# A change to a kernel

A Trainium2 kernel in raw Bass. Each change is traced through the code before it is run; then its result is given, and at the end why.

## The inputs

The reference program's inputs, by name, type and shape:

~~~text
x: float32 [8, 128, 512]
itok_B_2_6: int32 [8]
itok_Bx16_0_63: int32 [8, 16]
itok_B_207_1644: int32 [8]
condB_codebook: float32 [8]
itok_B_3_7: int32 [8]
L0_cond_W_gate: float32 [1376, 512]
L0_cond_W_up: float32 [1376, 512]
L0_cond_W_down: float32 [512, 1376]
L0_cond_A_gate: float32 [1, 16, 16, 512]
L0_cond_B_gate: float32 [1, 16, 1376, 16]
L0_cond_A_up: float32 [1, 16, 16, 512]
L0_cond_B_up: float32 [1, 16, 1376, 16]
L0_cond_A_down: float32 [1, 16, 16, 1376]
L0_cond_B_down: float32 [1, 16, 512, 16]
L1_cond_Wq: float32 [4096, 512]
L1_cond_Wk: float32 [1024, 512]
L1_cond_Wv: float32 [1024, 512]
L1_cond_Wo: float32 [512, 4096]
L1_cond_q_norm_w: float32 [128]
L1_cond_k_norm_w: float32 [128]
L1_cond_k_cache: float32 [64, 32, 8, 128]
L1_cond_v_cache: float32 [64, 32, 8, 128]
L2_cond_weight: float32 [512, 512]
L2_cond_scale_log: float32 [512, 4, 1]
L2_cond_lora_A: float32 [64, 512]
L2_cond_lora_B: float32 [512, 64]
L3_cond_weight: float32 [8, 512, 512]
~~~

## The kernel

This version passes the check below. Parts that the changes do not touch are left out, as marked.

~~~python
from contextlib import ExitStack
import numpy as np
import concourse.bass as bass
from concourse import mybir
F32 = mybir.dt.float32
F32R = mybir.dt.float32r
BF16 = mybir.dt.bfloat16
I32 = mybir.dt.int32
ALU = mybir.AluOpType
ACT = mybir.ActivationFunctionType
AX_X = mybir.AxisListType.X
P = 128
B, T, HID = 8, 128, 512
C = HID // P
F = 1376
FC = 11
FTAIL = F - (FC - 1) * P
RANK = 16
HALF = 4
HT = HALF * T
LR = HALF * RANK
D, HQ, HK = 128, 32, 8
REP = HQ // HK
NPP, PSIZE = 16, 32
L = NPP * PSIZE
LC = L // P
KEYS = L + T
KC = KEYS // P
SPLIT = KEYS // 2
QW = REP * D
QKV = QW + 2 * D
DEPTH = 4
UNITS = HK * B
LORA2 = 64
NCODE = 8
EPS = 1e-06
SCALE = 1.0 / float(np.sqrt(D))
NEG = -1e30
TWO_PI = 6.283185307179586
PI_A = 6.28125
PI_B = float(np.float32(TWO_PI - PI_A).view(np.uint32) & np.uint32(0xFFFFF000))
PI_B = float(np.uint32(PI_B).view(np.float32))
PI_C = float(np.float32(TWO_PI - PI_A - PI_B))
ROUND = 12582912.0
PI_IN = 3.1415925
LOWEST = -3.0e38
class Unit:
    def __init__(self, turn, k):
        self.turn, self.k = turn, k
    def __add__(self, n):
        return Unit(self.turn, self.k + n)
    def exists(self):
        return self.turn is not None or 0 <= self.k < UNITS
    def back(self, n):
        return self.turn is not None or self.k >= n
    def new_head(self):
        return self.k % B == 0 and self.exists() and (self.turn is not None or self.k > 0)
    @property
    def seq(self):
        return self.k % B
    @property
    def head(self):
        return self.k // B if self.turn is None else self.turn + self.k // B
    def count(self, per, n):
        return self.k * per + n if self.turn is None else self.turn * (B * per) + (self.k * per + n)
    def heads(self, per, n):
        return (self.k // B) * per + n if self.turn is None else self.turn * per + ((self.k // B) * per + n)
def run_steps(engine, step):
    for k in range(DEPTH):
        step(Unit(None, k))
    with engine.Fori(0, HK - 1) as turn:
        for k in range(DEPTH, DEPTH + B):
            step(Unit(turn, k))
    for k in range(UNITS - B + DEPTH, UNITS + DEPTH - 1):
        step(Unit(None, k))
def staged(u, kind, c):
    n = c // 2 + 1 + (2 if kind == "out" else 0)
    return u.heads(4 * 16, 16 * n)
def p_slot(u, h):
    return 2 * (u.k % 2) + h if h < 2 else 2 + h
def rows(m):
    return P if m < FC - 1 else FTAIL
def cond_resid_kernel(nc, ins, out):
    ctx = ExitStack()
    with ctx:
        def dram(name, shape):
            return nc.dram_tensor(name, shape, F32, kind="Internal").ap()
        def sem(name):
            return ctx.enter_context(nc.semaphore(name))
        def keep(name, shape, dt=F32):
            return ctx.enter_context(nc.sbuf_tensor(name, shape, dt))
# ... lines 92 to 94 left out
        sc0 = ctx.enter_context(nc.psum_tensor("sc0", [P, 2, 512], F32))
        sc1 = ctx.enter_context(nc.psum_tensor("sc1", [P, 2, 512], F32))
        ring0 = ctx.enter_context(nc.psum_tensor("ring0", [P, 512], F32))
        ring1 = ctx.enter_context(nc.psum_tensor("ring1", [P, 512], F32))
        o_ps = ctx.enter_context(nc.psum_tensor("o_ps", [P, 512], F32))
        proj_ps = ctx.enter_context(nc.psum_tensor("proj_ps", [P, 512], F32))
        score_ps = [sc0, sc1]
        ring = [ring0, ring1]
        gate_ps = [sc0[:, 0, :], sc0[:, 1, :]]
# ... lines 104 to 110 left out
        idx = keep("idx", [1, B * NPP + 2 * B], I32)
        l0 = ExitStack()
        def l0_sb(name, shape, dt=F32):
            return l0.enter_context(nc.sbuf_tensor(name, shape, dt))
        wg = l0_sb("wg", [P, C, F])
        wu = l0_sb("wu", [P, C, F])
        xT0 = l0_sb("xT0", [P, C, HT])
        lbg = l0_sb("lbg", [LR, F])
        lbu = l0_sb("lbu", [LR, F])
# ... lines 120 to 127 left out
        e_sb = l0_sb("e_sb", [P, 2, HT])
        r_sb = l0_sb("r_sb", [P, HT])
# ... lines 130 to 139 left out
        def l1_sb(name, shape, dt=F32):
            return l1.enter_context(nc.sbuf_tensor(name, shape, dt))
# ... lines 142 to 173 left out
        top = l1_sb("top", [P, 8])
        bias = l1_sb("bias", [P, 8])
        total = l1_sb("total", [P, 8])
        inv = l1_sb("inv", [P, 8])
        l1.close()
        l2 = ExitStack()
        def l2_sb(name, shape, dt=F32):
            return l2.enter_context(nc.sbuf_tensor(name, shape, dt))
        w2 = l2_sb("w2", [P, C, HID])
        w3 = l2_sb("w3", [P, 2, C, HID])
        x2T = l2_sb("x2T", [P, 2, C, T])
        x3T = l2_sb("x3T", [P, 2, C, T])
        l2.close()
        names = """idx_in x_in xT_in xT_in2 lbg_in2 lbu_in2 lad_in lbg_in lbu_in lbd_in wd_in l2_in code_in nw_in len_in
        ident_set iota_set blk_set const_set w2_put w2_in w2_ready delta delta_copied scale_exp w2_loaded
        t_gate t_up tb_gate tb_up gate_up exp_g inv_g gated act_set t_down tb_down down x1_added
        step_done ang_ready sin_ready rope_ready mask_ready x1T x1h x1l wqkv_h wqkv_l wo_h wo_l
        q_done kv_done q_copied k_copied q_sq k_sq q_ss k_ss q_var k_var q_pow k_pow
        qcos qsin qrope kcos ksin ksum krope kcT qT knT kch qh knh kcl ql knl
        score max_begun topped biased exped inverted normed_v normed_s pt pth ptl pv
        vh_set vl_set vnh_set vnl_set oh ol y y_added
        x2T_done x2T_copied l2_done x3_added x3T_done x3T_copied l3_done x4_added stored""".split()
        S = {n: sem(n) for n in names}
        w_in = [sem(f"w_in_{n}") for n in range(8)]
        lag_in = [sem(f"lag_in_{n}") for n in range(2)]
# ... lines 199 to 205 left out
        FQ = F // 4
        @block.sync
        def _(sp):
            def load(dst, src, s):
                sp.dma_start(dst, src).then_inc(s, 16)
            load(idx[:, 0:B * NPP], ins["pages"].rearrange("(a b) n -> a (b n)", a=1), S["idx_in"])
            load(idx[:, B * NPP:B * NPP + B], ins["ad0"].rearrange("(a b) -> a b", a=1), S["idx_in"])
            load(idx[:, B * NPP + B:], ins["ad3"].rearrange("(a b) -> a b", a=1), S["idx_in"])
            load(xT0[:, :, :], ins["xT"][:, :, 0:HT], S["xT_in"])
            sp.wait_ge(S["idx_in"], 48)
            def adapter(b):
                return sp.value_load(idx[0:1, B * NPP + b:B * NPP + b + 1], min_val=0, max_val=15)
            def lora_gate_up(hf):
                for j in range(HALF):
                    r = slice(j * RANK, (j + 1) * RANK)
                    a = adapter(hf * HALF + j)
                    load(lag[:, hf, :, r], ins["AgT"][bass.ds(a, 1), :, :, :].rearrange("a p c r -> (a p) c r"), lag_in[hf])
                    load(lau[:, hf, :, r], ins["AuT"][bass.ds(a, 1), :, :, :].rearrange("a p c r -> (a p) c r"), lau_in[hf])
                    if hf == 0:
                        load(lbg[r, :], ins["BgT"][bass.ds(a, 1), :, :].rearrange("a r f -> (a r) f"), S["lbg_in"])
                        load(lbu[r, :], ins["BuT"][bass.ds(a, 1), :, :].rearrange("a r f -> (a r) f"), S["lbu_in"])
            def piece(n):
                load(wg[:, :, n * FQ:(n + 1) * FQ], ins["WgT"][:, :, n * FQ:(n + 1) * FQ], w_in[2 * n])
                load(wu[:, :, n * FQ:(n + 1) * FQ], ins["WuT"][:, :, n * FQ:(n + 1) * FQ], w_in[2 * n + 1])
# ... lines 230 to 251 left out
            def of_head(pages, u):
                v = pages[u.seq, :, :, :].rearrange("(c p) h d -> p c (h d)", p=P)
                return v[:, :, bass.ds(u.head * D, D)]
            def load_k(u):
                if u.turn is None and u.k < B or u.turn is not None:
                    sp.wait_ge(page_in[u.seq], 2 * NPP * 16)
                if u.turn is not None or u.k >= 1:
                    sp.wait_ge(S["kcT"], u.count(1, 0))
                sp.dma_start(k_raw[:, :, :], of_head(k_pages, u)).then_inc(k_load, 16)
            def load_v(u):
                if u.turn is not None or u.k >= 1:
                    sp.wait_ge(S["vl_set"], u.count(1, 0))
                sp.dma_start(v_raw[:, :, :], of_head(v_pages, u)).then_inc(v_load, 16)
            def load_wqkv(u, c):
                sp.dma_start(stage[:, c % 2, :],
                             ins["Wqkv"][bass.ds(u.head, 1), :, c, :].rearrange("a p n -> (a p) n")
                             ).then_inc(stage_in[c % 2], 16)
            def load_wo(u, h):
                sp.dma_start(stage[:, h % 2, 0:HID],
                             ins["WoT"][bass.ds(u.head, 1), :, h, :].rearrange("a p n -> (a p) n")
                             ).then_inc(stage_in[h % 2], 16)
            first = Unit(None, 0)
            sp.wait_ge(S["down"], B)
            sp.wait_ge(S["w2_put"], 16 * C)
            for c in range(2):
# ... lines 277 to 282 left out
            for h in range(REP):
                sp.wait_ge(S["wqkv_l" if h < 2 else "wo_l"], h + 3 if h < 2 else h - 1)
                load_wo(first, h)
            def load_out(u, h):
                if u.new_head():
                    if h < 2:
                        sp.wait_ge(S["wqkv_l"], u.heads(C, h + 3))
                    else:
                        sp.wait_ge(S["wo_l"], u.heads(REP, h - 1))
                    load_wo(u, h)
            def load_in(u, c):
                if u.new_head():
                    if c < 2:
                        sp.wait_ge(S["wo_l"], (u + -1).heads(REP, c + 3))
                    else:
                        sp.wait_ge(S["wqkv_l"], u.heads(C, c - 1))
                    load_wqkv(u, c)
# ... lines 300 to 325 left out
        def _(pool):
# ... lines 327 to 329 left out
            pool.affine_select(out=ident[:, :], in_=ident[:, :], compare_op=ALU.not_equal, fill=1.0,
                               base=0, pattern=[[-1, P]], channel_multiplier=1).then_inc(S["ident_set"], 1)
            v = blk[:, :].rearrange("p (j t) -> p j t", j=HALF)
            pool.wait_ge(S["blk_set"], 1)
            pool.affine_select(out=v, in_=v, compare_op=ALU.is_ge, fill=0.0, base=0,
                               pattern=[[-RANK, HALF], [0, T]], channel_multiplier=1).then_inc(S["blk_set"], 1)
            pool.wait_ge(S["blk_set"], 2)
            pool.affine_select(out=v, in_=v, compare_op=ALU.is_ge, fill=0.0, base=RANK - 1,
                               pattern=[[RANK, HALF], [0, T]], channel_multiplier=-1).then_inc(S["blk_set"], 1)
            pool.memset(half_neg[:, :], -0.5).then_inc(S["const_set"], 1)
            pool.iota(pos_i[:, :], pattern=[[0, B]], base=0, channel_multiplier=1).then_inc(S["iota_set"], 1)
            pool.iota(key_i[:, :], pattern=[[1, L]], base=0, channel_multiplier=0).then_inc(S["iota_set"], 1)
            pool.dma_start(small[:, 0:NCODE], ins["code"].partition_broadcast(P)).then_inc(S["code_in"], 16)
            pool.dma_start(len_i[:, :], ins["lens"].partition_broadcast(P)).then_inc(S["len_in"], 16)
            pool.dma_start(nw[:, 0, :], ins["qw"].partition_broadcast(P)).then_inc(S["nw_in"], 16)
            pool.dma_start(nw[:, 1, :], ins["kw"].partition_broadcast(P)).then_inc(S["nw_in"], 16)
            pool.dma_start(nw[:, 2, 0:D // 2], ins["inv_freq"].partition_broadcast(P)).then_inc(S["nw_in"], 16)
            pool.dma_start(l2b[:, :], ins["lbT"]).then_inc(S["l2_in"], 16)
            pool.dma_start(l2a[:, :], ins["la"]).then_inc(S["l2_in"], 16)
            pool.wait_ge(S["gate_up"], 2 * FC)
            pool.dma_start(xT0[:, :, :], ins["xT"][:, :, HT:]).then_inc(S["xT_in2"], 16)
            pool.wait_ge(S["idx_in"], 48)
            for j in range(HALF):
                r = slice(j * RANK, (j + 1) * RANK)
                n = B * NPP + HALF + j
                a = pool.value_load(idx[0:1, n:n + 1], min_val=0, max_val=15)
                pool.dma_start(lbg[r, :], ins["BgT"][bass.ds(a, 1), :, :].rearrange("a r f -> (a r) f")).then_inc(S["lbg_in2"], 16)
                pool.dma_start(lbu[r, :], ins["BuT"][bass.ds(a, 1), :, :].rearrange("a r f -> (a r) f")).then_inc(S["lbu_in2"], 16)
            pool.wait_ge(S["rope_ready"], 4)
            pool.wait_ge(S["mask_ready"], 1)
            for g in range(C):
                if g:
                    pool.wait_ge(S["w2_put"], 16 * g)
                pool.dma_start(prep[:, 0, :], ins["W2T"][:, g, :]).then_inc(S["w2_in"], 16)
                pool.dma_start(prep[:, 1, :], ins["slT"][g, :].partition_broadcast(P)).then_inc(S["w2_in"], 16)
                pool.wait_ge(S["w2_ready"], g + 1)
                pool.dma_start(w2_dram[:, g, :], prep[:, 0, :]).then_inc(S["w2_put"], 16)
            def split_v(u):
                if not u.exists():
                    return
                pool.wait_ge(S["vh_set"], u.count(1, 1))
                pool.tensor_tensor(vl[:, u.k % 2, :, :], v_raw[:, :, :], vh[:, u.k % 2, :, :].bitcast(F32), ALU.subtract
                                   ).then_inc(S["vl_set"], 1)
            def turn_and_norm(u):
# ... lines 374 to 385 left out
                pool.wait_ge(S["qcos"], u.count(1, 1))
                pool.tensor_tensor(q_cos[:, :], q_cos[:, :], q_sin[:, :], ALU.add).then_inc(S["qrope"], 1)
                pool.wait_ge(S["k_copied"], u.count(1, 1))
                if u.back(1):
# ... lines 390 to 404 left out
            def step(u):
                turn_and_norm(u)
                split_v(u + -1)
# ... lines 408 to 410 left out
        def _(act_e):
            act_e.wait_ge(S["ang_ready"], 2)
            for n in range(2):
                act_e.activation(prep[:, 4 + n, :], prep[:, 2 + n, :], ACT.Sin).then_inc(S["sin_ready"], 1)
            def group_scale(g):
                act_e.wait_ge(S["delta"], g + 1)
                if g:
                    act_e.wait_ge(S["w2_ready"], g)
                act_e.activation(prep[:, 2, :], ring[1][:, :], ACT.Copy).then_inc(S["delta_copied"], 1)
                act_e.wait_ge(S["w2_in"], 32 * (g + 1))
                act_e.activation(prep[:, 1, :], prep[:, 1, :], ACT.Exp).then_inc(S["scale_exp"], 1)
            for hf in range(2):
                for m in range(FC):
                    n = hf * FC + m
                    act_e.wait_ge(S["gate_up"], 2 * n + 1)
                    if n >= 2:
                        act_e.wait_ge(S["act_set"], n - 1)
                    act_e.activation(e_sb[0:rows(m), n % 2, :], gate_ps[n % 2][0:rows(m), :], ACT.Exp,
                                     scale=-1.0).then_inc(S["exp_g"], 1)
                if hf == 0:
                    for g in range(C):
                        group_scale(g)
            for b in range(B):
                act_e.wait_ge(S["x1T"], b + 1)
                act_e.activation(xh[:, b, :, :], ring[b % 2][:, :].rearrange("p (c t) -> p c t", c=C),
                                 ACT.Copy).then_inc(S["x1h"], 1)
            def split_wqkv(u, c):
                if c == 0 and u.back(1):
                    act_e.wait_ge(S["kv_done"], u.count(1, 0))
                act_e.wait_ge(stage_in[c % 2], staged(u, "in", c))
                act_e.activation(wh[:, c, :], stage[:, c % 2, :], ACT.Copy).then_inc(S["wqkv_h"], 1)
            def split_wo(u, h):
                if h == 0 and u.back(1):
                    act_e.wait_ge(S["y"], u.count(1, 0))
                act_e.wait_ge(stage_in[h % 2], staged(u, "out", h))
                act_e.activation(woh[:, h, :], stage[:, h % 2, 0:HID], ACT.Copy).then_inc(S["wo_h"], 1)
            def new_wqkv(u, c):
                if u.new_head():
                    split_wqkv(u, c)
            def new_wo(u, h):
                if u.new_head():
                    split_wo(u, h)
            def exp(u, h):
                if not u.exists():
                    return
                act_e.wait_ge(S["biased"], u.count(REP, h + 1))
                if h == 0 and u.back(1):
                    act_e.wait_ge(S["inverted"], u.count(REP, 0))
                act_e.activation(p_sb[:, p_slot(u, h), :], p_sb[:, p_slot(u, h), :], ACT.Exp, bias=bias[:, h:h + 1],
                                 scale=rstd[:, u.k % 2, h:h + 1], accum_out=total[:, h:h + 1]
                                 ).then_inc(S["exped"], 1)
            def normalise(u, h):
                if not u.exists():
                    return
                act_e.wait_ge(S["inverted"], u.count(REP, h + 1))
                act_e.activation(p_sb[:, p_slot(u, h), :], p_sb[:, p_slot(u, h), :], ACT.Copy,
                                 scale=inv[:, h:h + 1]).then_inc(S["normed_s"], 1)
            def high_pt(u, c):
                if not u.exists():
                    return
                act_e.wait_ge(S["pt"], u.count(KC, c + 1))
                if u.back(1):
                    act_e.wait_ge(S["pv"], u.count(KC, c + 1 - KC))
                act_e.activation(pTh[:, c, :], ring[c % 2][:, :], ACT.Copy).then_inc(S["pth"], 1)
            def high_v(u):
                if not u.exists():
                    return
                act_e.wait_ge(v_load, u.count(16, 16))
                if u.back(2):
                    act_e.wait_ge(S["pv"], (u + -2).count(KC, KC))
                act_e.activation(vh[:, u.k % 2, :, :], v_raw[:, :, :], ACT.Copy).then_inc(S["vh_set"], 1)
            def high_o(u):
                if not u.exists():
                    return
                act_e.wait_ge(S["pv"], u.count(KC, KC))
                if u.back(1):
                    act_e.wait_ge(S["y"], u.count(1, 0))
                act_e.activation(oTh[:, :], o_ps[:, :], ACT.Copy).then_inc(S["oh"], 1)
            def copy_q(u):
                if not u.exists():
                    return
                act_e.wait_ge(S["q_done"], u.count(1, 1))
                if u.back(1):
                    act_e.wait_ge(S["qcos"], u.count(1, 0))
                    act_e.wait_ge(S["qsin"], u.count(2, 0))
                act_e.activation(q_sb[:, :], proj_ps[:, :], ACT.Copy).then_inc(S["q_copied"], 1)
            def square_q(u):
                if not u.exists():
                    return
                act_e.wait_ge(S["q_copied"], u.count(1, 1))
                if u.back(1):
                    act_e.wait_ge(S["q_ss"], u.count(1, 0))
                act_e.activation(sq_q[:, :], q_sb[:, :], ACT.Square).then_inc(S["q_sq"], 1)
            def copy_k(u):
                if not u.exists():
                    return
                act_e.wait_ge(S["kv_done"], u.count(1, 1))
                if u.back(1):
                    act_e.wait_ge(S["kcos"], u.count(1, 0))
                    act_e.wait_ge(S["ksin"], u.count(2, 0))
                act_e.activation(k_sb[:, :], proj_ps[:, 0:D], ACT.Copy).then_inc(S["k_copied"], 1)
            def high_new_v(u):
                if not u.exists():
                    return
                act_e.wait_ge(S["kv_done"], u.count(1, 1))
                if u.back(4):
                    act_e.wait_ge(S["pv"], (u + -4).count(KC, KC))
                act_e.activation(vnh[:, u.k % 4, :], proj_ps[:, D:2 * D], ACT.Copy).then_inc(S["vnh_set"], 1)
            def square_k(u):
                if not u.exists():
                    return
                act_e.wait_ge(S["k_copied"], u.count(1, 1))
                if u.back(1):
                    act_e.wait_ge(S["k_ss"], u.count(1, 0))
                act_e.activation(sq_k[:, :], k_sb[:, :], ACT.Square).then_inc(S["k_sq"], 1)
            def slot_free(u):
                if u.back(2):
                    act_e.wait_ge(S["score"], (u + -2).count(REP, REP))
            def high_cached_k(u):
                if not u.exists():
                    return
                slot_free(u)
                act_e.wait_ge(S["kcT"], u.count(1, 1))
                act_e.activation(kTh[:, u.k % 2, 0:L], ring[1][:, :], ACT.Copy).then_inc(S["kch"], 1)
            def high_q(u):
                if not u.exists():
                    return
                slot_free(u)
                act_e.wait_ge(S["qT"], u.count(1, 1))
                act_e.activation(qTh[:, u.k % 2, :], ring[0][:, :], ACT.Copy).then_inc(S["qh"], 1)
            def high_new_k(u):
                if not u.exists():
                    return
                slot_free(u)
                act_e.wait_ge(S["knT"], u.count(1, 1))
                act_e.activation(kTh[:, u.k % 2, L:KEYS], ring[1][:, 0:T], ACT.Copy).then_inc(S["knh"], 1)
# ... lines 547 to 593 left out
        def _(pe):
            mm = nc.tensor.matmul
            pe.wait_ge(S["ident_set"], 2)
            def delta(g):
                if g:
                    pe.wait_ge(S["delta_copied"], g)
                else:
                    pe.wait_ge(S["l2_in"], 32)
                mm(ring[1][:, :], l2a[:, g * P:(g + 1) * P], l2b[:, :], start=True, stop=True).then_inc(S["delta"], 1)
            for hf in range(2):
                pe.wait_ge(S["xT_in2" if hf else "xT_in"], 16)
                pe.wait_ge(lag_in[hf], 16 * HALF)
                pe.wait_ge(lau_in[hf], 16 * HALF)
                if hf:
                    pe.wait_ge(S["delta_copied"], C)
                    pe.wait_ge(S["tb_down"], 1)
                for n, (la, name) in enumerate(((lag, "t_gate"), (lau, "t_up"))):
                    for c in range(C):
                        i = mm(ring[n][0:LR, :], la[:, hf, c, :], xT0[:, c, :], start=c == 0, stop=c == C - 1)
                    i.then_inc(S[name], 1)
                pe.wait_ge(S["lbg_in2" if hf else "lbg_in"], 16 * HALF)
                pe.wait_ge(S["lbu_in2" if hf else "lbu_in"], 16 * HALF)
                for m in range(FC):
                    n = hf * FC + m
                    fs = slice(m * P, m * P + rows(m))
                    piece = min((m * P + rows(m) - 1) // FQ, 3)
                    for k, (w, lb, bank, ready) in enumerate(((wg, lbg, gate_ps, "tb_gate"), (wu, lbu, up_ps, "tb_up"))):
                        if hf == 0:
                            pe.wait_ge(w_in[2 * piece + k], 16)
                        if n >= 2:
                            pe.wait_ge(S["act_set"], n - 1)
                        for c in range(C):
                            mm(bank[n % 2][0:rows(m), :], w[:, c, fs], xT0[:, c, :], start=c == 0, stop=False)
                        if m == 0:
                            pe.wait_ge(S[ready], hf + 1)
                        mm(bank[n % 2][0:rows(m), :], lb[:, fs], tb[:, k, :], start=False, stop=True
                           ).then_inc(S["gate_up"], 1)
                pe.wait_ge(S["act_set"], FC * (hf + 1))
                pe.wait_ge(S["lad_in"], 32 * B)
                pe.wait_ge(S["tb_gate"], hf + 1)
                for m in range(FC):
                    i = mm(ring[0][0:LR, :], lad[0:rows(m), hf, m, :], act[0:rows(m), m, :], start=m == 0, stop=m == FC - 1)
                i.then_inc(S["t_down"], 1)
                pe.wait_ge(S["wd_in"], 32)
                pe.wait_ge(S["lbd_in"], 16 * B)
                for j in range(HALF):
                    b = hf * HALF + j
                    if b >= 2:
                        pe.wait_ge(S["x1_added"], b - 1)
                    ts = slice(j * T, (j + 1) * T)
                    if hf == 0:
                        delta(j)
                    for m in range(FC):
                        mm(down_ps[b % 2], act[0:rows(m), m, ts], wd[0:rows(m), m, :], start=m == 0, stop=False)
                    if j == 0:
                        pe.wait_ge(S["tb_down"], hf + 1)
                    mm(down_ps[b % 2], tb[:, 2, ts], lbd[:, hf, :], start=False, stop=True).then_inc(S["down"], 1)
            for b in range(B):
                pe.wait_ge(S["x1_added"], b + 1)
                if b >= 2:
                    pe.wait_ge(S["x1l"], b - 1)
# ... lines 655 to 657 left out
            def project(u, cols, width, name):
                b = u.seq
                if cols == 0 and u.turn is None and u.k < B:
                    pe.wait_ge(S["x1l"], b + 1)
                    pe.wait_ge(S["x1h"], b + 1)
                k = 0
                for c in range(C):
                    if cols == 0 and b == 0:
                        pe.wait_ge(S["wqkv_h"], u.heads(C, c + 1))
                        pe.wait_ge(S["wqkv_l"], u.heads(C, c + 1))
# ... lines 668 to 671 left out
            def project_q(u):
                if not u.exists():
                    return
                if u.back(3):
                    pe.wait_ge(S["y_added"], (u + -3).count(1, 1))
                elif u.k >= 1:
                    pe.wait_ge(S["k_copied"], u.count(1, 0))
                    pe.wait_ge(S["vnl_set"], u.count(1, 0))
                else:
                    pe.wait_ge(S["x1_added"], B)
                project(u, 0, QW, "q_done")
            def project_kv(u):
                if not u.exists():
                    return
                pe.wait_ge(S["q_copied"], u.count(1, 1))
                project(u, QW, 2 * D, "kv_done")
# ... lines 688 to 767 left out
            def transpose_queries(u):
                if not u.exists():
                    return
                pe.wait_ge(S["qrope"], u.count(1, 1))
                if u.back(2):
                    pe.wait_ge(S["ptl"], (u + -2).count(KC, 5))
                elif u.k == 1:
                    pe.wait_ge(S["ql"], 1)
                for h in range(REP):
                    i = nc.tensor.transpose(ring[0][:, h * P:(h + 1) * P], q_cos[:, h * P:(h + 1) * P], ident[:, :])
                i.then_inc(S["qT"], 1)
            def transpose_new(u):
                if not u.exists():
                    return
                pe.wait_ge(S["krope"], u.count(1, 1))
                pe.wait_ge(S["kcl"], u.count(1, 1))
                nc.tensor.transpose(ring[1][:, 0:P], k_cos[:, :], ident[:, :]).then_inc(S["knT"], 1)
# ... lines 785 to 806 left out
            def layer3(b):
                pe.wait_ge(w3_load[b % 2], 16 * (b // 2 + 1))
                if b >= 1:
                    pe.wait_ge(S["x4_added"], b)
                for c in range(C):
                    i = mm(down_ps[1], x3T[:, b % 2, c, :], w3[:, b % 2, c, :], start=c == 0, stop=c == C - 1)
                i.then_inc(S["l3_done"], 1)
            def turn_x(b, slot, name, waits):
                for w, v in waits:
                    pe.wait_ge(S[w], v)
                for c in range(C):
                    i = nc.tensor.transpose(ring[slot][:, c * P:(c + 1) * P], x_sb[:, b, c * P:(c + 1) * P], ident[:, :])
                i.then_inc(S[name], 1)
# ... lines 820 to 838 left out
        def _(dve):
            v = nc.vector
            chain = [0]
            def then(ins):
                chain[0] += 1
                ins.then_inc(S["step_done"], 1)
                dve.wait_ge(S["step_done"], chain[0])
# ... lines 846 to 857 left out
            for n, quarter in enumerate((0.0, 0.25)):
# ... lines 859 to 864 left out
                then(v.scalar_tensor_tensor(red, turns, -PI_C, red, ALU.mult, ALU.add))
                then(v.tensor_scalar(red, red, quarter * TWO_PI, PI_IN, ALU.add, ALU.min))
                v.tensor_scalar(red, red, -PI_IN, None, ALU.max).then_inc(S["ang_ready"], 1)
            then(v.tensor_scalar(nw[:, 0, :], nw[:, 0, :], SCALE, None, ALU.mult))
            key = prep[:, 6, :]
            then(v.tensor_copy(key, key_i))
            v.memset(mask[:, :, L:KEYS], 0.0)
            for b in range(B):
# ... lines 873 to 877 left out
            def wide(n, s):
                return nw[:, n, s * 64:(s + 1) * 64].unsqueeze(1).to_broadcast([P, B, 64])
# ... lines 880 to 884 left out
                                       ALU.mult, ALU.mult).then_inc(S["rope_ready"], 1)
            dve.wait_ge(S["code_in"], 16)
            code, cmax, thr = small[:, 0:NCODE], small[:, 33:34], small[:, 8:8 + NCODE - 1]
            then(v.tensor_reduce(cmax, code, AX_X, ALU.max, apply_absolute_value=True))
            then(v.tensor_scalar(cmax, cmax, 1e-8, None, ALU.max))
            then(v.reciprocal(cmax, cmax))
            then(v.tensor_scalar(code, code, cmax, None, ALU.mult))
            then(v.tensor_tensor(thr, small[:, 0:NCODE - 1], small[:, 1:NCODE], ALU.add))
            then(v.tensor_scalar(thr, thr, 0.5, None, ALU.mult))
            def weight2(g):
                w, scale, delta, tmp, norm = (prep[:, n, :] for n in range(5))
                leaf = [prep[:, 5 + n, :] for n in range(4)]
                dve.wait_ge(S["delta_copied"], g + 1)
                dve.wait_ge(S["scale_exp"], g + 1)
                then(v.tensor_scalar(delta, delta, 0.5, None, ALU.mult))
                then(v.tensor_tensor(w, w, delta, ALU.add))
                then(v.reciprocal(tmp, scale))
                then(v.tensor_tensor(norm, w, tmp, ALU.mult))
                for n in range(4):
                    t = thr[:, 2 * n:2 * n + 1]
                    v.tensor_scalar(leaf[n], norm, t, code[:, 2 * n + 1:2 * n + 2], ALU.is_gt, ALU.mult)
                    then(v.tensor_scalar(tmp, norm, t, code[:, 2 * n:2 * n + 1], ALU.is_le, ALU.mult))
                    then(v.tensor_tensor(leaf[n], leaf[n], tmp, ALU.add))
                for t, low, high in ((1, 0, 1), (5, 2, 3), (3, 0, 2)):
                    then(v.tensor_scalar(tmp, norm, thr[:, t:t + 1], None, ALU.is_gt))
                    then(v.copy_predicated(leaf[low], tmp.bitcast(I32), leaf[high]))
                then(v.tensor_tensor(tmp, leaf[0], norm, ALU.subtract))
                then(v.tensor_tensor(tmp, tmp, norm, ALU.add))
                then(v.tensor_tensor(tmp, tmp, scale, ALU.mult))
                v.tensor_tensor(w, tmp, delta, ALU.add).then_inc(S["w2_ready"], 1)
            dve.wait_ge(S["blk_set"], 3)
            for hf in range(2):
                dve.wait_ge(S["t_gate"], hf + 1)
                v.tensor_tensor(tb[:, 0, :], ring[0][0:LR, :], blk[:, :], ALU.mult).then_inc(S["tb_gate"], 1)
                dve.wait_ge(S["t_up"], hf + 1)
                v.tensor_tensor(tb[:, 1, :], ring[1][0:LR, :], blk[:, :], ALU.mult).then_inc(S["tb_up"], 1)
                for m in range(FC):
                    n = hf * FC + m
                    r = rows(m)
                    e = e_sb[0:r, n % 2, :]
                    dve.wait_ge(S["exp_g"], n + 1)
                    v.tensor_scalar(e, e, 1.0, None, ALU.add).then_inc(S["inv_g"], 1)
                    dve.wait_ge(S["inv_g"], 2 * n + 1)
                    v.reciprocal(r_sb[0:r, :], e).then_inc(S["inv_g"], 1)
                    dve.wait_ge(S["inv_g"], 2 * n + 2)
                    v.tensor_tensor(e, gate_ps[n % 2][0:r, :], r_sb[0:r, :], ALU.mult).then_inc(S["gated"], 1)
                    dve.wait_ge(S["gated"], n + 1)
                    dve.wait_ge(S["gate_up"], 2 * n + 2)
                    if m == 0 and hf:
                        dve.wait_ge(S["down"], HALF)
                    v.tensor_tensor(act[0:r, m, :], e, up_ps[n % 2][0:r, :], ALU.mult).then_inc(S["act_set"], 1)
                dve.wait_ge(S["t_down"], hf + 1)
                v.tensor_tensor(tb[:, 2, :], ring[0][0:LR, :], blk[:, :], ALU.mult).then_inc(S["tb_down"], 1)
                if hf == 0:
                    dve.wait_ge(S["x_in"], 16)
                for j in range(HALF):
                    b = hf * HALF + j
                    dve.wait_ge(S["down"], b + 1)
                    v.tensor_tensor(x_sb[:, b, :], x_sb[:, b, :], down_ps[b % 2], ALU.add).then_inc(S["x1_added"], 1)
                    if hf == 0:
                        weight2(j)
            for b in range(B):
                dve.wait_ge(S["x1h"], b + 1)
                v.tensor_tensor(xl[:, b, :, :], ring[b % 2][:, :].rearrange("p (c t) -> p c t", c=C),
                                xh[:, b, :, :].bitcast(F32), ALU.subtract).then_inc(S["x1l"], 1)
            def split_wqkv(u, c):
                dve.wait_ge(S["wqkv_h"], u.heads(C, c + 1))
                v.tensor_tensor(wl[:, c, :], stage[:, c % 2, :], wh[:, c, :].bitcast(F32), ALU.subtract
                                ).then_inc(S["wqkv_l"], 1)
            def split_wo(u, h):
                dve.wait_ge(S["wo_h"], u.heads(REP, h + 1))
                v.tensor_tensor(wol[:, h, :], stage[:, h % 2, 0:HID], woh[:, h, :].bitcast(F32), ALU.subtract
                                ).then_inc(S["wo_l"], 1)
            def new_wqkv(u, c):
                if u.new_head():
                    split_wqkv(u, c)
            def new_wo(u, h):
                if u.new_head():
                    split_wo(u, h)
            def mask_max(u, h):
                if not u.exists():
                    return
                dve.wait_ge(S["score"], u.count(REP, h + 1))
                ago = 2 if h < 2 else 1
                if u.back(ago):
                    dve.wait_ge(S["pt"], (u + -ago).count(KC, KC))
# ... lines 971 to 983 left out
            def invert(u, h):
                if not u.exists():
                    return
                dve.wait_ge(S["exped"], u.count(REP, h + 1))
                if (h == 1 or h == 2) and u.back(1):
                    dve.wait_ge(S["normed_s"], u.count(2, h - 2))
                v.reciprocal(inv[:, h:h + 1], total[:, h:h + 1]).then_inc(S["inverted"], 1)
            def normalise(u, h):
                if not u.exists():
                    return
                dve.wait_ge(S["inverted"], u.count(REP, h + 1))
                v.tensor_scalar(p_sb[:, p_slot(u, h), :], p_sb[:, p_slot(u, h), :], inv[:, h:h + 1], None, ALU.mult
                                ).then_inc(S["normed_v"], 1)
            def low_pt(u, c):
                if not u.exists():
                    return
                dve.wait_ge(S["pth"], u.count(KC, c + 1))
                v.tensor_tensor(pTl[:, c, :], ring[c % 2][:, :], pTh[:, c, :].bitcast(F32), ALU.subtract
                                ).then_inc(S["ptl"], 1)
            def low_o(u):
                if not u.exists():
                    return
                dve.wait_ge(S["oh"], u.count(1, 1))
                v.tensor_tensor(oTl[:, :], o_ps[:, :], oTh[:, :].bitcast(F32), ALU.subtract).then_inc(S["ol"], 1)
            def add_y(u):
                if not u.exists():
                    return
                dve.wait_ge(S["y"], u.count(1, 1))
                v.tensor_tensor(x_sb[:, u.seq, :], x_sb[:, u.seq, :], proj_ps[:, :], ALU.add).then_inc(S["y_added"], 1)
            def cos_q(u):
                if not u.exists():
                    return
                dve.wait_ge(S["q_copied"], u.count(1, 1))
                if u.back(1):
                    dve.wait_ge(S["qT"], u.count(1, 0))
                v.tensor_tensor(q_cos[:, :].rearrange("p (h d) -> p h d", h=REP),
                                q_sb[:, :].rearrange("p (h d) -> p h d", h=REP),
                                rope_tab[:, 0, u.seq, :].unsqueeze(1).to_broadcast([P, REP, D]),
                                ALU.mult).then_inc(S["qcos"], 1)
            def mean_square_q(u):
                if not u.exists():
                    return
                par = u.k % 2
                dve.wait_ge(S["q_sq"], u.count(1, 1))
                if u.back(2):
                    dve.wait_ge(S["q_pow"], u.count(1, -1))
                v.tensor_reduce(var[:, par, 0:REP], sq_q[:, :].rearrange("p (h d) -> p h d", h=REP), AX_X, ALU.add
                                ).then_inc(S["q_ss"], 1)
                dve.wait_ge(S["q_ss"], u.count(1, 1))
                v.tensor_scalar(var[:, par, 0:REP], var[:, par, 0:REP], 1.0 / D, EPS, ALU.mult, ALU.add
                                ).then_inc(S["q_var"], 1)
            def low_cached_k(u):
                if not u.exists():
                    return
                dve.wait_ge(S["kch"], u.count(1, 1))
                v.tensor_tensor(kTl[:, u.k % 2, 0:L], ring[1][:, :], kTh[:, u.k % 2, 0:L].bitcast(F32), ALU.subtract
                                ).then_inc(S["kcl"], 1)
            def cos_k(u):
                if not u.exists():
                    return
                dve.wait_ge(S["k_copied"], u.count(1, 1))
                if u.back(1):
                    dve.wait_ge(S["knT"], u.count(1, 0))
                v.tensor_tensor(k_cos[:, :], k_sb[:, :], rope_tab[:, 2, u.seq, :], ALU.mult).then_inc(S["kcos"], 1)
            def mean_square_k(u):
                if not u.exists():
                    return
                par = u.k % 2
                dve.wait_ge(S["k_sq"], u.count(1, 1))
                if u.back(2):
                    dve.wait_ge(S["k_pow"], u.count(1, -1))
                v.tensor_reduce(var[:, par, REP:REP + 1], sq_k[:, :], AX_X, ALU.add).then_inc(S["k_ss"], 1)
                dve.wait_ge(S["k_ss"], u.count(1, 1))
                v.tensor_scalar(var[:, par, REP:REP + 1], var[:, par, REP:REP + 1], 1.0 / D, EPS, ALU.mult, ALU.add
                                ).then_inc(S["k_var"], 1)
            def low_new_v(u):
                if not u.exists():
                    return
                dve.wait_ge(S["vnh_set"], u.count(1, 1))
                v.tensor_tensor(vnl[:, u.k % 4, :], proj_ps[:, D:2 * D], vnh[:, u.k % 4, :].bitcast(F32), ALU.subtract
                                ).then_inc(S["vnl_set"], 1)
            def sum_k(u):
                if not u.exists():
                    return
                dve.wait_ge(S["ksin"], u.count(2, 2))
                dve.wait_ge(S["kcos"], u.count(1, 1))
                v.tensor_tensor(k_cos[:, :], k_cos[:, :], k_sin[:, :], ALU.add).then_inc(S["ksum"], 1)
            def scale_k(u):
                if not u.exists():
                    return
                dve.wait_ge(S["ksum"], u.count(1, 1))
                dve.wait_ge(S["k_pow"], u.count(1, 1))
                v.tensor_scalar(k_cos[:, :], k_cos[:, :], rstd[:, u.k % 2, REP:REP + 1], None, ALU.mult
                                ).then_inc(S["krope"], 1)
            def low_q(u):
                if not u.exists():
                    return
                dve.wait_ge(S["qh"], u.count(1, 1))
                v.tensor_tensor(qTl[:, u.k % 2, :], ring[0][:, :], qTh[:, u.k % 2, :].bitcast(F32), ALU.subtract
                                ).then_inc(S["ql"], 1)
            def low_new_k(u):
                if not u.exists():
                    return
                dve.wait_ge(S["knh"], u.count(1, 1))
                v.tensor_tensor(kTl[:, u.k % 2, L:KEYS], ring[1][:, 0:T], kTh[:, u.k % 2, L:KEYS].bitcast(F32), ALU.subtract
                                ).then_inc(S["knl"], 1)
# ... lines 1090 to 1130 left out
            def add3(b):
                dve.wait_ge(S["l2_done"], b + 1)
                v.tensor_tensor(x_sb[:, b, :], x_sb[:, b, :], down_ps[0], ALU.add).then_inc(S["x3_added"], 1)
            def add4(b):
                dve.wait_ge(S["l3_done"], b + 1)
                dve.wait_ge(S["x3_added"], b + 1)
                v.tensor_tensor(x_sb[:, b, :], x_sb[:, b, :], down_ps[1], ALU.add).then_inc(S["x4_added"], 1)
            dve.wait_ge(S["y_added"], UNITS)
            for b in range(B):
# ... lines 1140 to 1143 left out
def kernel(**inputs):
# ... lines 1145 to 1149 left out
    def blocks(w):
        *lead, k, n = w.shape
        return _np.moveaxis(w.reshape(*lead, k // P, P, n), -3, -2)
    def lora_in(a):
        return blocks(a[0].transpose(0, 2, 1))
# ... lines 1155 to 1192 left out
    ins = {k[3:]: nc.dram_tensor(k, a.shape, _mybir.dt.from_np(a.dtype), kind="ExternalInput").ap()
           for k, a in arrays.items()}
    out = nc.dram_tensor("out", (B, T, HID), F32, kind="ExternalOutput").ap()
# ... lines 1196 to 1199 left out
~~~

## The check

Each version is built for the chip and then run in the instruction-level simulator with its race detector on. The run must end, and the outputs must be finite and agree with the reference within bounds. A version can fail by a data race, a semaphore race, a deadlock, NaN or inf, wrong values, a read of memory that it has not written, or a refusal by the build. The simulator fills memory that was never written with NaN and refuses most reads of bytes that still belong to an earlier tile.

## Change 1, to the kernel above

~~~diff
--- before.py
+++ after.py
@@ -186,7 +186,7 @@
         l2.close()
         names = """idx_in x_in xT_in xT_in2 lbg_in2 lbu_in2 lad_in lbg_in lbu_in lbd_in wd_in l2_in code_in nw_in len_in
         ident_set iota_set blk_set const_set w2_put w2_in w2_ready delta delta_copied scale_exp w2_loaded
-        t_gate t_up tb_gate tb_up gate_up exp_g inv_g gated act_set t_down tb_down down x1_added
+        t_gate t_up tb_gate tb_up gate_up exp_g ln_g sigmoid gated act_set t_down tb_down down x1_added
         step_done ang_ready sin_ready rope_ready mask_ready x1T x1h x1l wqkv_h wqkv_l wo_h wo_l
         q_done kv_done q_copied k_copied q_sq k_sq q_ss k_ss q_var k_var q_pow k_pow
         qcos qsin qrope kcos ksin ksum krope kcT qT knT kch qh knh kcl ql knl
@@ -425,11 +425,14 @@
                     act_e.wait_ge(S["gate_up"], 2 * n + 1)
                     if n >= 2:
                         act_e.wait_ge(S["act_set"], n - 1)
-                    act_e.activation(e_sb[0:rows(m), n % 2, :], gate_ps[n % 2][0:rows(m), :], ACT.Exp,
-                                     scale=-1.0).then_inc(S["exp_g"], 1)
-                if hf == 0:
-                    for g in range(C):
-                        group_scale(g)
+                    e = e_sb[0:rows(m), n % 2, :]
+                    act_e.activation(e, gate_ps[n % 2][0:rows(m), :], ACT.Exp, scale=-1.0).then_inc(S["exp_g"], 1)
+                    act_e.wait_ge(S["exp_g"], n + 1)
+                    act_e.activation(e, e, ACT.Ln, bias=1.0).then_inc(S["ln_g"], 1)
+                    act_e.wait_ge(S["ln_g"], n + 1)
+                    act_e.activation(e, e, ACT.Exp, scale=-1.0).then_inc(S["sigmoid"], 1)
+                    if n >= 2 and (n - 2) % 4 == 0 and (n - 2) // 4 < C:
+                        group_scale((n - 2) // 4)
             for b in range(B):
                 act_e.wait_ge(S["x1T"], b + 1)
                 act_e.activation(xh[:, b, :, :], ring[b % 2][:, :].rearrange("p (c t) -> p c t", c=C),
@@ -605,7 +608,7 @@
                 pe.wait_ge(lag_in[hf], 16 * HALF)
                 pe.wait_ge(lau_in[hf], 16 * HALF)
                 if hf:
-                    pe.wait_ge(S["delta_copied"], C)
+                    pe.wait_ge(S["delta_copied"], 3)
                     pe.wait_ge(S["tb_down"], 1)
                 for n, (la, name) in enumerate(((lag, "t_gate"), (lau, "t_up"))):
                     for c in range(C):
@@ -628,6 +631,10 @@
                             pe.wait_ge(S[ready], hf + 1)
                         mm(bank[n % 2][0:rows(m), :], lb[:, fs], tb[:, k, :], start=False, stop=True
                            ).then_inc(S["gate_up"], 1)
+                    if n % 4 == 1 and n // 4 < C:
+                        if n == 1:
+                            pe.wait_ge(S["tb_up"], 1)
+                        delta(n // 4)
                 pe.wait_ge(S["act_set"], FC * (hf + 1))
                 pe.wait_ge(S["lad_in"], 32 * B)
                 pe.wait_ge(S["tb_gate"], hf + 1)
@@ -641,8 +648,6 @@
                     if b >= 2:
                         pe.wait_ge(S["x1_added"], b - 1)
                     ts = slice(j * T, (j + 1) * T)
-                    if hf == 0:
-                        delta(j)
                     for m in range(FC):
                         mm(down_ps[b % 2], act[0:rows(m), m, ts], wd[0:rows(m), m, :], start=m == 0, stop=False)
                     if j == 0:
@@ -891,27 +896,30 @@
             then(v.tensor_scalar(code, code, cmax, None, ALU.mult))
             then(v.tensor_tensor(thr, small[:, 0:NCODE - 1], small[:, 1:NCODE], ALU.add))
             then(v.tensor_scalar(thr, thr, 0.5, None, ALU.mult))
-            def weight2(g):
+            def weight2(g, part):
                 w, scale, delta, tmp, norm = (prep[:, n, :] for n in range(5))
                 leaf = [prep[:, 5 + n, :] for n in range(4)]
-                dve.wait_ge(S["delta_copied"], g + 1)
-                dve.wait_ge(S["scale_exp"], g + 1)
-                then(v.tensor_scalar(delta, delta, 0.5, None, ALU.mult))
-                then(v.tensor_tensor(w, w, delta, ALU.add))
-                then(v.reciprocal(tmp, scale))
-                then(v.tensor_tensor(norm, w, tmp, ALU.mult))
-                for n in range(4):
-                    t = thr[:, 2 * n:2 * n + 1]
-                    v.tensor_scalar(leaf[n], norm, t, code[:, 2 * n + 1:2 * n + 2], ALU.is_gt, ALU.mult)
-                    then(v.tensor_scalar(tmp, norm, t, code[:, 2 * n:2 * n + 1], ALU.is_le, ALU.mult))
-                    then(v.tensor_tensor(leaf[n], leaf[n], tmp, ALU.add))
-                for t, low, high in ((1, 0, 1), (5, 2, 3), (3, 0, 2)):
-                    then(v.tensor_scalar(tmp, norm, thr[:, t:t + 1], None, ALU.is_gt))
-                    then(v.copy_predicated(leaf[low], tmp.bitcast(I32), leaf[high]))
-                then(v.tensor_tensor(tmp, leaf[0], norm, ALU.subtract))
-                then(v.tensor_tensor(tmp, tmp, norm, ALU.add))
-                then(v.tensor_tensor(tmp, tmp, scale, ALU.mult))
-                v.tensor_tensor(w, tmp, delta, ALU.add).then_inc(S["w2_ready"], 1)
+                if part == 0:
+                    dve.wait_ge(S["delta_copied"], g + 1)
+                    dve.wait_ge(S["scale_exp"], g + 1)
+                    then(v.tensor_scalar(delta, delta, 0.5, None, ALU.mult))
+                    then(v.tensor_tensor(w, w, delta, ALU.add))
+                    then(v.reciprocal(tmp, scale))
+                    then(v.tensor_tensor(norm, w, tmp, ALU.mult))
+                elif part < 3:
+                    for n in (2 * part - 2, 2 * part - 1):
+                        t = thr[:, 2 * n:2 * n + 1]
+                        v.tensor_scalar(leaf[n], norm, t, code[:, 2 * n + 1:2 * n + 2], ALU.is_gt, ALU.mult)
+                        then(v.tensor_scalar(tmp, norm, t, code[:, 2 * n:2 * n + 1], ALU.is_le, ALU.mult))
+                        then(v.tensor_tensor(leaf[n], leaf[n], tmp, ALU.add))
+                else:
+                    for t, low, high in ((1, 0, 1), (5, 2, 3), (3, 0, 2)):
+                        then(v.tensor_scalar(tmp, norm, thr[:, t:t + 1], None, ALU.is_gt))
+                        then(v.copy_predicated(leaf[low], tmp.bitcast(I32), leaf[high]))
+                    then(v.tensor_tensor(tmp, leaf[0], norm, ALU.subtract))
+                    then(v.tensor_tensor(tmp, tmp, norm, ALU.add))
+                    then(v.tensor_tensor(tmp, tmp, scale, ALU.mult))
+                    v.tensor_tensor(w, tmp, delta, ALU.add).then_inc(S["w2_ready"], 1)
             dve.wait_ge(S["blk_set"], 3)
             for hf in range(2):
                 dve.wait_ge(S["t_gate"], hf + 1)
@@ -922,17 +930,15 @@
                     n = hf * FC + m
                     r = rows(m)
                     e = e_sb[0:r, n % 2, :]
-                    dve.wait_ge(S["exp_g"], n + 1)
-                    v.tensor_scalar(e, e, 1.0, None, ALU.add).then_inc(S["inv_g"], 1)
-                    dve.wait_ge(S["inv_g"], 2 * n + 1)
-                    v.reciprocal(r_sb[0:r, :], e).then_inc(S["inv_g"], 1)
-                    dve.wait_ge(S["inv_g"], 2 * n + 2)
-                    v.tensor_tensor(e, gate_ps[n % 2][0:r, :], r_sb[0:r, :], ALU.mult).then_inc(S["gated"], 1)
+                    dve.wait_ge(S["sigmoid"], n + 1)
+                    v.tensor_tensor(e, gate_ps[n % 2][0:r, :], e, ALU.mult).then_inc(S["gated"], 1)
                     dve.wait_ge(S["gated"], n + 1)
                     dve.wait_ge(S["gate_up"], 2 * n + 2)
                     if m == 0 and hf:
                         dve.wait_ge(S["down"], HALF)
                     v.tensor_tensor(act[0:r, m, :], e, up_ps[n % 2][0:r, :], ALU.mult).then_inc(S["act_set"], 1)
+                    if 3 <= n < 3 + 4 * C:
+                        weight2((n - 3) // 4, (n - 3) % 4)
                 dve.wait_ge(S["t_down"], hf + 1)
                 v.tensor_tensor(tb[:, 2, :], ring[0][0:LR, :], blk[:, :], ALU.mult).then_inc(S["tb_down"], 1)
                 if hf == 0:
@@ -941,8 +947,6 @@
                     b = hf * HALF + j
                     dve.wait_ge(S["down"], b + 1)
                     v.tensor_tensor(x_sb[:, b, :], x_sb[:, b, :], down_ps[b % 2], ALU.add).then_inc(S["x1_added"], 1)
-                    if hf == 0:
-                        weight2(j)
             for b in range(B):
                 dve.wait_ge(S["x1h"], b + 1)
                 v.tensor_tensor(xl[:, b, :, :], ring[b % 2][:, :].rearrange("p (c t) -> p c t", c=C),
~~~

### Trace

1. The hunks, in order.
- Names: `inv_g` goes; `ln_g` and `sigmoid` come in.
- ScalarE gate loop: `e_sb[.., n % 2, :]` now gets Exp, Ln with `bias=1.0`, then Exp with `scale=-1.0`. `group_scale(g)` moves from the end of hf 0 to n = 2, 6, 10, 14. It touches `ring[1]`, `prep` 1 and 2, `delta_copied`, `w2_in`, `scale_exp`.
- TensorE at hf 1: the `delta_copied` wait falls from C = 4 to 3.
- TensorE gate loop: `delta(n // 4)` after n = 1, 5, 9, 13, with a `tb_up` wait at n = 1; it writes `ring[1]`.
- TensorE down loop: `delta(j)` is removed.
- VectorE `weight2(g, part)`: the body is split in four parts over `prep` 0 to 8.
- VectorE gate loop: the add and the reciprocal go, the product reads `e` directly, and `weight2` parts run at n = 3 to 18.
- VectorE down loop: `weight2(j)` is removed.

2. Names. `inv_g` was incremented and waited for only in the removed VectorE lines among those printed. `ln_g` and `sigmoid` are in the string that builds `S`, so both exist. The reciprocal's use of `r_sb` goes, which is harmless.

3. The sigmoid arithmetic. Exp(-g), then Ln(1·e + 1), then Exp(-ln) gives 1/(1+exp(-g)). The product `gate_ps * e` is silu(g), as before. Each in-place ACTIVATE is preceded by a wait on the previous one: `act_e.wait_ge(S["exp_g"], n + 1)` and `act_e.wait_ge(S["ln_g"], n + 1)`. VectorE waits for `sigmoid` n+1. In this product one input is PSUM and the other is SBUF, which is legal. The Trainium skill's "ScalarE: Activation LUTs" page lets scale and bias be immediates, so the bias of 1.0 is an allowed form.

4. Reuse of `e_sb` slots. Does Exp at n overwrite the slot while VectorE reads slot n-2? At n = 2 the wait is `act_set` ≥ 1, which VectorE posts after its last read of `e` for n = 0. At n = 21 the wait is `act_set` ≥ 20, posted by n = 19. The slot is free each time.

5. `ring[1]` on TensorE. In hf 0, t_up fills `ring[1][0:LR]`. VectorE reads it and posts `tb_up` 1. TensorE already waits for that at m = 0, k = 1, and again by `pe.wait_ge(S["tb_up"], 1)` before `delta(0)`. `delta(1)` at n = 5 waits for `delta_copied` 1, and `delta(2)` at n = 9 waits for 2. At hf 1, t_up waits for 3, which is exactly the number of deltas by then. `delta(3)` at n = 13 comes after `tb_up` 2 was waited for at m = 0 of hf 1. For the later x1T transpose into `ring[1]`, TensorE has waited for `act_set` 22. VectorE reaches that only after `weight2(3, 0)` at n = 15 waited for `delta_copied` 4. So the bank is ordered throughout.

6. ScalarE's `group_scale(0)` at n = 2. Its waits are:
- `delta` ≥ 1, posted by TensorE after n = 1: met.
- no `w2_ready` wait, since g = 0.
- after the copy, `act_e.wait_ge(S["w2_in"], 32 * (g + 1))`, that is 32.
Who posts `w2_in`? The Pool block does: two DMAs of 16 per group, `pool.dma_start(prep[:, 0, :], ...)` and `pool.dma_start(prep[:, 1, :], ...)`. That gives 32 per group, which matches the wait exactly. These stand after, in Pool's program order:
`pool.wait_ge(S["gate_up"], 2 * FC)`, which is 22,
then the `xT0` reload, the `lbg`/`lbu` reloads, and the `rope_ready` and `mask_ready` waits. The diff touches none of these. Can `gate_up` reach 22 while ScalarE stands at n = 2?

7. The counts by hand.
- ScalarE, n = 0 and 1: `sigmoid` 1 and 2. At n = 2 it needs `gate_up` ≥ 5 and `act_set` ≥ 1, both reachable; `sigmoid` becomes 3. Then it enters `group_scale(0)`, copies the delta (`delta_copied` 1), and stands at `w2_in` ≥ 32.
- VectorE, n = 0, 1, 2: uses `sigmoid` 1, 2, 3, so `act_set` becomes 3. At n = 3 it waits for `sigmoid` ≥ 4, which ScalarE posts only at its n = 3.
- TensorE, n = 2 needs `act_set` ≥ 1, n = 3 needs 2, n = 4 needs 3: all met. Two increments per n give `gate_up` = 10 after n = 4. At n = 5 it waits for `act_set` ≥ 4, which VectorE cannot give.
- Pool: stands at `gate_up` ≥ 22 with the value at 10.
Thus Pool waits for TensorE, TensorE for VectorE, VectorE for ScalarE, and ScalarE for Pool's DMA.

8. Could another path break the ring? The Pool wait sits on the issuing sequencer, so the later DMAs are not issued before it passes; the skill's "DMA: Bandwidth & Descriptors" page says any semaphore wait happens on the issuing sequencer before dispatch. Lines 230 to 251 of the sync block are left out, but a further `w2_in` increment there would upset the exact count of 32 per group that protects `prep` 1. Before the change, `group_scale` ran only after all 11 gate tiles of hf 0, for which `gate_up` reaches 22 without it. That old position is what kept the Pool wait satisfiable.

9. The remaining places. `weight2` parts: group g's `w2_ready` is posted at n = 6 + 4g. ScalarE's `group_scale(g+1)` runs after `sigmoid` of that same n, so those two do not block each other. Group 3 ends at n = 18, within 22. `prep[:, 2, :]` is written at n = 2 after `act_set` 1, when VectorE has left the angle work of its prefix. All sixteen parts keep `tmp`, `norm` and leaves in `prep`, and the gate tiles between them touch `e_sb`, `act`, and PSUM only. No fault is found here.

10. Weighing. The wait cycle depends on counts alone and is met on every schedule, at the third gate tile of hf 0. No race or bad value was found before it. A refusal over the Ln bias operand is only a slight possibility. The forecast is a deadlock: ScalarE at `w2_in` 32, Pool at `gate_up` 22.

Verdict before the run: it deadlocks (chance of passing: 3 in 100).

### Result

The version deadlocked.

~~~text
DeadlockException: Deadlock detected!
simulate(): machine quiescent with 27 timeline(s) still parked — deadlock:
  Core 0: PL waits for PE, PE waits for DVE, DVE waits for ACT, ACT waits for PL.
  The program has branches, so an instruction said to be still to come may never run.
  Core 0: PL is stuck at I-2703 (DMACopy, kernel.py:350): gate_up (Sem130) is 10 and must be >= 22. PE I-4688 (Matmult, kernel.py:632) would add 1, but comes 4 instructions after I-4684, where PE is stuck; 33 more instructions would add to it.
  Core 0: PE is stuck at I-4684 (Matmult, kernel.py:629): act_set (Sem135) is 3 and must be >= 4. DVE I-7903 (TensorTensor, kernel.py:939) would add 1, but comes 2 instructions after I-7900, where DVE is stuck; 18 more instru
~~~

## Trying a fix

Step 7 of the trace found this ring: PL's `gate_up` 10 against 22 and PE's `act_set` 3 against 4 are its counts. The moved `group_scale` call set it off. Pool must load groups 0 to 2 first, yet reload before waiting for `w2_ready` 3, which comes in hf 1.

~~~diff
--- before.py
+++ after.py
@@ -347,13 +347,14 @@
             pool.dma_start(l2b[:, :], ins["lbT"]).then_inc(S["l2_in"], 16)
             pool.dma_start(l2a[:, :], ins["la"]).then_inc(S["l2_in"], 16)
-            pool.wait_ge(S["gate_up"], 2 * FC)
-            pool.dma_start(xT0[:, :, :], ins["xT"][:, :, HT:]).then_inc(S["xT_in2"], 16)
-            pool.wait_ge(S["idx_in"], 48)
-            for j in range(HALF):
-                r = slice(j * RANK, (j + 1) * RANK)
-                n = B * NPP + HALF + j
-                a = pool.value_load(idx[0:1, n:n + 1], min_val=0, max_val=15)
-                pool.dma_start(lbg[r, :], ins["BgT"][bass.ds(a, 1), :, :].rearrange("a r f -> (a r) f")).then_inc(S["lbg_in2"], 16)
-                pool.dma_start(lbu[r, :], ins["BuT"][bass.ds(a, 1), :, :].rearrange("a r f -> (a r) f")).then_inc(S["lbu_in2"], 16)
+            def load_second_half():
+                pool.wait_ge(S["gate_up"], 2 * FC)
+                pool.dma_start(xT0[:, :, :], ins["xT"][:, :, HT:]).then_inc(S["xT_in2"], 16)
+                pool.wait_ge(S["idx_in"], 48)
+                for j in range(HALF):
+                    r = slice(j * RANK, (j + 1) * RANK)
+                    n = B * NPP + HALF + j
+                    a = pool.value_load(idx[0:1, n:n + 1], min_val=0, max_val=15)
+                    pool.dma_start(lbg[r, :], ins["BgT"][bass.ds(a, 1), :, :].rearrange("a r f -> (a r) f")).then_inc(S["lbg_in2"], 16)
+                    pool.dma_start(lbu[r, :], ins["BuT"][bass.ds(a, 1), :, :].rearrange("a r f -> (a r) f")).then_inc(S["lbu_in2"], 16)
             pool.wait_ge(S["rope_ready"], 4)
             pool.wait_ge(S["mask_ready"], 1)
@@ -363,4 +364,6 @@
                 pool.dma_start(prep[:, 0, :], ins["W2T"][:, g, :]).then_inc(S["w2_in"], 16)
                 pool.dma_start(prep[:, 1, :], ins["slT"][g, :].partition_broadcast(P)).then_inc(S["w2_in"], 16)
+                if g == 2:
+                    load_second_half()
                 pool.wait_ge(S["w2_ready"], g + 1)
                 pool.dma_start(w2_dram[:, g, :], prep[:, 0, :]).then_inc(S["w2_put"], 16)
~~~

Groups 0 and 1 reach `w2_ready` 2 by n = 10, within hf 0, so Pool passes `gate_up` 22 and loads the second half before it waits for `w2_ready` 3 at n = 14. The `rope_ready` and `mask_ready` waits are met by VectorE's prefix, ahead of its gate loop. The remaining risks are a left-out wait, a memory overlap now that groups 2 and 3 end in hf 1, or the accuracy of the Ln form; none shows in the printed lines. Chance of passing: 86 in 100.

The patched version passed the check.

The run confirms that the ring is gone and that the Ln form and the memory reuse pass the check; nothing was run on a chip. The patch cures the fault. It gives up an early reload, now behind `w2_ready` 2, the group 1 store and group 2's loads. "Pool must load groups 0 to 2 first" overstates: ScalarE needs group 2 only at n = 10, after posting `sigmoid` 11, so groups 0 and 1 suffice.

## Why change 1 failed

The rule that decides the case comes from the code: Pool runs its stream in order, so a DMA written after a wait is not issued until that wait passes. In the first kernel `group_scale` ran after all 11 gate tiles of hf 0, which kept the Pool wait harmless. A chip would hang too, since the ring consists of semaphore counts that do not depend on timing; not run.

The trace in hindsight. The forecast before the first run was right. Step 7 decided it, on the Pool order quoted in step 6, and both hold.

Step 8 reasoned about the left-out sync lines, that a further `w2_in` increment there would upset the exact count of 32. The message bears out that nothing there broke the ring, with ACT waiting for PL. The doubt in step 10 about the Ln bias operand was settled as to the build when the program reached the simulator, and as to the values when the patched version passed.

To carry over. When a wait is moved earlier into a loop, follow the DMA that feeds it back to its issuing queue, and check whether any wait standing before that DMA needs work, on any engine, that can come only after the moved wait has passed.
